# A change to a kernel

A Trainium2 kernel in raw Bass. Each change is traced through the code before it is run; then its result is given, and at the end why.

## The inputs

From the reference program:

~~~python
kernel_name = 'mk_adaln_ffn_d4_seqx_r4_04f6e2'
~~~

The reference program's inputs, by name, type and shape:

~~~text
x: float32 [2, 1024, 256]
itok_B_0_8: int32 [2]
itok_B_0_2: int32 [2]
itok_B_0_30: int32 [2]
itok_B_0_15: int32 [2]
L0_cond_W1: float32 [10, 256, 64]
L0_cond_b1: float32 [10, 64]
L0_cond_W2: float32 [10, 64, 256]
L0_cond_b2: float32 [10, 256]
L0_cond_gamma: float32 [10, 256]
L0_cond_beta: float32 [10, 256]
L0_ffn_Wr: float32 [256, 8]
L0_ffn_br: float32 [8]
L0_ffn_W1: float32 [8, 256, 1024]
L0_ffn_b1: float32 [8, 1024]
L0_ffn_W2: float32 [8, 1024, 256]
L0_ffn_b2: float32 [8, 256]
L1_cond_W1: float32 [256, 64]
L1_cond_b1: float32 [64]
L1_cond_v: float32 [64]
L1_ffn_W1: float32 [8, 256, 1024]
L1_ffn_b1: float32 [8, 1024]
L1_ffn_W2: float32 [8, 1024, 256]
L1_ffn_b2: float32 [8, 256]
L1_ffn_Wr: float32 [256, 8]
L1_ffn_br: float32 [8]
L2_cond_W: float32 [32, 256, 256]
L2_cond_b: float32 [32, 256]
L2_ffn_w_red: float32 [256, 16]
L2_ffn_wg: float32 [8, 16]
L2_ffn_W1: float32 [8, 256, 512]
L2_ffn_b1: float32 [8, 512]
L2_ffn_W2: float32 [8, 512, 256]
L2_ffn_b2: float32 [8, 256]
L3_cond_weight: float32 [16, 256, 256]
L3_cond_bias: float32 [16, 256]
L3_ffn_router_weight: float32 [32, 256]
L3_ffn_e_score_bias: float32 [32]
L3_ffn_gate_up_proj: float32 [32, 256, 256]
L3_ffn_down_proj: float32 [32, 256, 128]
L3_ffn_shared_gate_w: float32 [256, 256]
L3_ffn_shared_up_w: float32 [256, 256]
L3_ffn_shared_down_w: float32 [256, 256]
~~~

## The kernel

This version passes the check below. Parts that the changes do not touch are left out, as marked.

~~~python
import concourse.bass as bass
from concourse import mybir
from contextlib import ExitStack
F32 = mybir.dt.float32
F32R = mybir.dt.float32r
I32 = mybir.dt.int32
ALU = mybir.AluOpType
ACT = mybir.ActivationFunctionType
AX = mybir.AxisListType
P = 128
B, SEQ, D = 2, 1024, 256
NT = B * SEQ // P
TPB = SEQ // P
CH = 512
NC = B * SEQ // CH
TPC = CH // P
KD = D // P
A0 = 64
GR = 16
SUB = 512
FB = SUB // P
LN_EPS = 1e-5
# ... lines 23 to 28 left out
SPARSE = (1, 2)
BT = 256
BTT = BT // P
BLOCKS = B * SEQ // BT + 8
STEPS = BLOCKS // 2
PW = D + 2
def build(nc, t):
    with ExitStack() as ctx:
        def sb(name, shape, dt=F32):
            return ctx.enter_context(nc.sbuf_tensor(name, shape, dt))
        def sem(name):
            return ctx.enter_context(nc.semaphore(name))
        X = sb("x_tok", [P, NT, D])
        Z = sb("z_tok", [P, NT, D])
# ... lines 43 to 56 left out
        HF = sb("hidden_f32", [P, FB, CH])
        HTh = sb("hidden_hi", [P, 2, FB, CH], F32R)
        HTl = sb("hidden_lo", [P, 2, FB, CH], F32R)
        SC = sb("scratch", [P, 8, CH])
        G = sb("gates", [P, NT, E3S + 1])
# ... lines 62 to 69 left out
        Zf = Z[:].rearrange("p t d -> p (t d)")
# ... lines 71 to 80 left out
        MODEi = sb("mode_int", [P, B], I32)
# ... lines 82 to 86 left out
        CB0 = sb("cond0_b1", [A0, B])
        CB1 = sb("cond1_b1", [A0, 1])
        CB3 = sb("cond3_b", [P, B, KD])
        V1 = sb("cond1_v", [A0, 1])
        RW = [GR if L == 2 else 8 if L < 2 else E3 for L in range(4)]
        Rr = [sb(f"router_raw{L}", [P, KD, RW[L]]) for L in range(4)]
        Rh = [sb(f"router_hi{L}", [P, KD, RW[L]], F32R) for L in range(4)]
# ... lines 94 to 100 stand in the diff
        JCi = sb("j_col_int", [P, TPB], I32)
        MD = sb("mode", [P, B, 8])
        TM = sb("tri", [P, 3, P])
        ONE = sb("ones", [P, P])
        PS = ctx.enter_context(nc.psum_tensor("ps", [P, 8, CH], F32))
        RS = SC[:, 7, :]
        DM = W2r[:, 0:B * P].rearrange("p (b j) -> p b j", b=B)
        XTh, XTl = (x[:, 0, :].rearrange("p (b k n) -> p b k n", b=2, k=KD) for x in (W1h, W1l))
        s_x = [sem(f"x_in{c}") for c in range(NC)]
# ... lines 110 to 114 left out
        s_rows = sem("rows_in")
# ... lines 116 to 128 left out
        s_ch = {L: sem(f"cond_h{L}") for L in (0, 1, 3)}
        s_chf = {1: sem("cond_hf1")}
        s_chi = {L: sem(f"cond_hi{L}") for L in (0, 1, 3)}
# ... lines 132 to 137 stand in the diff
        s_z0 = sem("z0_tile")
        s_sc = sem("score_ps")
        s_sc_sb = sem("score_row")
# ... lines 141 to 151 left out
        s_gate = sem("gates")
        s_gt = sem("gates_t_ps")
        s_gts = sem("gates_t")
# ... lines 155 to 202 left out
        s_yb = [sem(f"y_buffer{L}") for L in SPARSE]
        s_blocks = sem("blocks_done")
        s_row = sem("cond2_row")
# ... lines 206 to 211 stand in the diff
        UPI = 2 * NC
        block = ctx.enter_context(nc.Block())
        @block.sync
        def _(sp):
            sp.dma_start(IDS[0:1, 0:8], t["ids"]).then_inc(s_ids, 16)
            for c in range(NC):
                sp.dma_start(X[:, c * TPC:(c + 1) * TPC, :],
                             t["x"].rearrange("b (t p) d -> p (b t) d", p=P)[:, c * TPC:(c + 1) * TPC, :]
                             ).then_inc(s_x[c], 16)
            sp.wait_ge(s_ids, 16)
            lang = [sp.value_load(IDS[0:1, b:b + 1], min_val=0, max_val=9) for b in range(B)]
            for b in range(B):
# ... lines 224 to 229 left out
            for b in range(B):
                sp.dma_start(CB0[:, b:b + 1], t["L0_cond_b1"][bass.ds(lang[b], 1), :].rearrange("o a -> a o")
                             ).then_inc(s_cb0, 16)
            for b in range(B):
                for n, name in enumerate(("L0_cond_b2", "L0_cond_gamma", "L0_cond_beta")):
                    sp.dma_start(HF[:, n, b * D:(b + 1) * D],
                                 t[name][bass.ds(lang[b], 1), :].broadcast_to([P, D])).then_inc(s_rows, 16)
# ... lines 237 to 247 left out
            cat = [sp.value_load(IDS[0:1, 4 + b:5 + b], min_val=0, max_val=31) for b in range(B)]
            emb = [sp.value_load(IDS[0:1, 6 + b:7 + b], min_val=0, max_val=15) for b in range(B)]
            for b in range(B):
# ... lines 251 to 293 left out
            for L in range(4):
# ... lines 295 to 316 left out
                if L in (1, 2):
                    row = cat if L == 1 else emb
                    for b in range(B):
# ... lines 320 to 326 left out
            for c in range(NC):
                sp.dma_start(t["out"].rearrange("b (t p) d -> p (b t) d", p=P)[:, c * TPC:(c + 1) * TPC, :],
                             X[:, c * TPC:(c + 1) * TPC, :]).then_inc(s_out, 16)
            sp.wait_ge(s_out, 16 * NC)
        @block.gpsimd
        def _(gp):
            gp.dma_start(MODEi[:], t["L1_mode"].unsqueeze(0).broadcast_to([P, B])).then_inc(s_mode, 16)
            gp.memset(ident[:], 0.0).then_inc(s_const0, 1)
            gp.memset(TM[:], 1.0).then_inc(s_const0, 1)
            gp.memset(ONE[:], 1.0).then_inc(s_const, 1)
            gp.iota(JCi[:], [[P, TPB]], base=0, channel_multiplier=1).then_inc(s_const, 1)
            gp.iota(IOi[:], [[1, 64]], base=0, channel_multiplier=0).then_inc(s_const, 1)
            gp.wait_ge(s_const0, 2)
            gp.affine_select(out=ident[:], in_=ident[:], compare_op=ALU.not_equal, fill=1.0, base=0,
                             pattern=[[-1, P]], channel_multiplier=1).then_inc(s_const, 1)
            gp.affine_select(out=TM[:, 0, :], in_=TM[:, 0, :], compare_op=ALU.is_ge, fill=0.0, base=0,
                             pattern=[[1, P]], channel_multiplier=-1).then_inc(s_const, 1)
            gp.affine_select(out=TM[:, 1, :], in_=TM[:, 1, :], compare_op=ALU.is_ge, fill=0.0, base=0,
# ... lines 345 to 350 stand in the diff
            gp.wait_ge(s_zero, 1)
# ... lines 352 to 358 stand in the diff
                gp.tensor_tensor(Z[:, n, :], Z[:, n, :], HF[:, 1, b * D:(b + 1) * D], ALU.mult).then_inc(s_pool, 1)
                gp.wait_ge(s_pool, n + 1)
                gp.tensor_tensor(Z[:, n, :], Z[:, n, :], HF[:, 2, b * D:(b + 1) * D], ALU.add).then_inc(s_z0, 1)
            for L in range(2):
                gp.wait_ge(s_slot, L + 1)
                if L == 0:
                    gp.wait_ge(s_zst, 16 * 2 * BLOCKS * BT // (P * NT))
                for n in range(NT):
                    gp.indirect_dma_start(XS, bass.IndirectOffsetOnAxis(ap=SLOT[:, n:n + 1], axis=0),
                                          Z[:, n, :], None).then_inc(s_scat, 16)
                gp.wait_ge(s_scat, 16 * NT * (L + 1))
                gp.wait_ge(s_list, L + 1)
                steps = gp.value_load(BLK[L][0:1, 63:64], min_val=1, max_val=STEPS)
                gp.sem_inc(s_yb[L], 2)
                with gp.Fori(0, STEPS) as i:
                    with gp.If(i < steps):
                        for k in range(2):
                            gp.wait_ge(s_yev[L], BTT * (i * 2 + k + 2))
                            dst = YS.rearrange("(i k t p) d -> i k p t d", k=2, t=BTT, p=P)
                            gp.dma_start(dst[bass.ds(i, 1), k].rearrange("o p t d -> p (o t) d"), YB[:, k]
                                         ).then_inc(s_yst[L][k], 16)
                            gp.wait_ge(s_yst[L][k], i * 16 + 16)
                            gp.sem_inc(s_yb[L], 1)
                gp.sem_inc(s_blocks, 1)
                for n in range(NT):
                    gp.indirect_dma_start(Z[:, n, :], None, YS,
# ... lines 385 to 387 left out
        def _(pe):
            def mm3(out, lh, ll, rh, rl, first, last):
                nc.tensor.matmul(out, lh, rh, start=first, stop=False)
                nc.tensor.matmul(out, lh, rl, start=False, stop=False)
                return nc.tensor.matmul(out, ll, rh, start=False, stop=last)
            def transposes(n, src, ready):
                for c in range(NC):
                    ready(c)
                    for k in range(KD):
# ... lines 397 to 399 left out
                        for j in range(TPC):
                            last = nc.tensor.transpose(PS[:, g % 4, j * P:(j + 1) * P],
                                                       src[:, c * TPC + j, k * P:(k + 1) * P], ident[:])
                        last.then_inc(s_tps, 1)
            def routing(L, wait_feat):
                fh, fl = FEAT[L]
                E = RW[L]
                for n in range(NT):
                    if n % TPC == 0:
                        wait_feat(n // TPC)
                    for k in range(KD):
                        last = mm3(PS[:, 4, n * E:(n + 1) * E], fh[:, k, n * P:(n + 1) * P],
                                   fl[:, k, n * P:(n + 1) * P], Rh[L][:, k, :], Rl[L][:, k, :], k == 0, k == KD - 1)
                last.then_inc(s_lg, 1)
            def bias(L):
# ... lines 415 to 421 stand in the diff
                if L in SPARSE:
                    pe.wait_ge(s_list, L)
                for n in range(NT):
                    if n >= 4:
                        pe.wait_ge(s_bu, NT * L + n - 3)
# ... lines 427 to 433 stand in the diff
                    for f in range(FB):
                        if f == 0 and c == 0:
                            pe.wait_ge(s_wsplit[L], (q + NC) // NC if isinstance(q, int) else q[0] * 2 + u // NC + 1)
                        if not (isinstance(q, int) and q == 0):
                            pe.wait_ge(s_hhi[L], FB * (q[0] * UPI + u - 1) + f + 1)
                        for k in range(KD):
                            w = slice(k * SUB + f * P, k * SUB + (f + 1) * P)
                            last = mm3(PS[:, f, :], W1h[:, s, w], W1l[:, s, w],
                                       fh[:, k, c * CH:(c + 1) * CH], fl[:, k, c * CH:(c + 1) * CH],
                                       k == 0, k == KD - 1)
                        last.then_inc(s_hps[L], 1)
                def output(i, u):
                    s, c = u // NC, u % NC
                    pe.wait_ge(s_hlo[L], FB * (i * UPI + u + 1))
                    for j in range(TPC):
                        pe.wait_ge(s_yfree[L], TPC * (i * UPI + u) + j + 1)
                        for f in range(FB):
                            tok = slice(j * P, (j + 1) * P)
                            w = slice(f * D, (f + 1) * D)
                            last = mm3(PS[:, 4 + j, 0:D], HTh[:, u % 2, f, tok], HTl[:, u % 2, f, tok],
                                       W2h[:, s, w], W2l[:, s, w], f == 0, f == FB - 1)
                        last.then_inc(s_y[L], 1)
                def step(i, final):
                    for u in range(UPI):
                        if not (final and u == UPI - 1):
# ... lines 459 to 464 stand in the diff
                step(steps - 1, True)
            def ranks(L):
                pe.wait_ge(s_oh, L + 1)
# ... lines 468 to 470 left out
            def blocks(L):
                NF = LAYERS[SPARSE[L]][1] // P
                def trans(i, k, par=None):
# ... lines 474 to 477 left out
                    for m in range(KD):
                        for tt in range(BTT):
                            last = nc.tensor.transpose(PS[:, 6 + k, m * BT + tt * P:m * BT + (tt + 1) * P],
                                                       XB[:, k, tt, m * P:(m + 1) * P], ident[:])
                    last.then_inc(s_xps[L], 1)
                def hidden(i, k, first=False):
# ... lines 484 to 486 left out
                    for f in range(NF):
# ... lines 488 to 490 left out
                        for m in range(KD):
                            w = slice((m * NF + f) * P, (m * NF + f + 1) * P)
                            last = mm3(out, WB1h[:, k, w], WB1l[:, k, w], XTh[:, k, m, :], XTl[:, k, m, :],
                                       m == 0, m == KD - 1)
                        last.then_inc(s_hps[SPARSE[L]], 1)
                def output(i, k):
# ... lines 497 to 499 left out
                    for j in range(BTT):
                        pe.wait_ge(s_yev[L], BTT * q + j + 1)
                        for f in range(NF):
                            tok = slice((f % 2) * BT + j * P, (f % 2) * BT + (j + 1) * P)
                            w = slice(f * D, (f + 1) * D)
                            last = mm3(PS[:, 4 + j, 0:D], HTh[:, k, f // 2, tok], HTl[:, k, f // 2, tok],
                                       WB2h[:, k, w], WB2l[:, k, w], f == 0, f == NF - 1)
                        last.then_inc(s_y[SPARSE[L]], 1)
# ... lines 508 to 523 left out
            def ffn3():
                fh, fl = FEAT[3]
                def hidden(i, u, first=False):
# ... lines 527 to 529 left out
                    for g in range(2):
                        if not first:
                            pe.wait_ge(s_hm3, i * UPI + u + 1)
                        for k in range(KD):
                            w = slice(k * D + g * P, k * D + (g + 1) * P)
                            last = mm3(PS[:, 2 * (u % 2) + g, :], W1h[:, s, w], W1l[:, s, w],
                                       fh[:, k, c * CH:(c + 1) * CH], fl[:, k, c * CH:(c + 1) * CH],
                                       k == 0, k == KD - 1)
                        last.then_inc(s_hps[3], 1)
                def output(i, u):
                    s = u // NC
                    pe.wait_ge(s_hlo[3], i * UPI + u + 1)
                    for j in range(TPC):
                        pe.wait_ge(s_yfree[3], YC + TPC * (i * UPI + u - 1) + j + 1)
                        tok = slice(j * P, (j + 1) * P)
# ... lines 545 to 552 left out
                            output(i, u)
                        with pe.If(i + 1 < steps):
                            hidden(i, UPI)
                        output(i, UPI - 1)
# ... lines 557 to 563 stand in the diff
                    pe.wait_ge(s_chi[0], c - 1)
                for k in range(KD):
                    w = slice(b * KD * A0 + k * A0, b * KD * A0 + (k + 1) * A0)
# ... lines 567 to 572 stand in the diff
                    if n >= 2:
                        pe.wait_ge(s_cyf, n - 1)
                    w = slice(256 + b * D, 256 + (b + 1) * D)
                    mm3(PS[:, 6 + n % 2, 0:D], HTh[0:A0, c % 2, 0, j * P:(j + 1) * P],
                        HTl[0:A0, c % 2, 0, j * P:(j + 1) * P], W1h[0:A0, 1, w], W1l[0:A0, 1, w],
                        True, True).then_inc(s_cy, 1)
# ... lines 579 to 586 stand in the diff
                return lambda c: pe.wait_ge(s_yfree[L], 4 + TPC * (NSUB[L] * NC - NC + c + 1))
            transposes("x1", X, tiles_done(0))
            pe.wait_ge(s_csplit[1], 1)
            for c in range(NC):
# ... lines 591 to 593 left out
                for k in range(KD):
                    w = slice(k * A0, (k + 1) * A0)
                    last = mm3(PS[0:A0, 4 + c % 2, :], W1h[:, 1, w], W1l[:, 1, w], TAh[:, k, c * CH:(c + 1) * CH],
                               TAl[:, k, c * CH:(c + 1) * CH], k == 0, k == KD - 1)
                last.then_inc(s_ch[1], 1)
# ... lines 599 to 601 left out
            for n in range(NT):
                nc.tensor.matmul(PS[:, 6, n:n + 1], HF[0:A0, n // TPC, (n % TPC) * P:(n % TPC + 1) * P], V1[:],
                                 start=True, stop=True)
            for c in range(NC):
                last = nc.tensor.matmul(PS[:, c, :], SC[0:A0, 7, 0:P], HF[0:A0, c, :], start=True, stop=True)
            last.then_inc(s_sc, 1)
            pe.wait_ge(s_sc_sb, 1)
            pe.wait_ge(s_xr, NT + 1)
            for b in range(B):
                if b:
                    pe.wait_ge(s_z1, TPB * b)
                for lb in range(TPB):
                    q = b * TPB + lb
                    pe.wait_ge(s_plo, q + 1)
                    for jt in range(TPB):
                        last = mm3(PS[:, jt, 0:PW], HTh[:, q % 2, jt // 4, (jt % 4) * P:(jt % 4 + 1) * P],
                                   HTl[:, q % 2, jt // 4, (jt % 4) * P:(jt % 4 + 1) * P],
                                   XRh[:, q, :], XRl[:, q, :], lb == 0, lb == TPB - 1)
                    last.then_inc(s_pmm, 1)
            pe.wait_ge(s_z1, NT)
            transposes("z1", Z, lambda c: None)
            routing(1, lambda c: pe.wait_ge(s_tlo, TR0["z1"] + KD * (c + 1)))
            ranks(0)
            bias(1)
            blocks(0)
            def linear_cond(L):
                n = f"x{L}"
                transposes(n, X, tiles_done(L - 1))
                pe.wait_ge(s_csplit[L], 1)
                for c in range(NC):
                    b = c // (NC // B)
                    pe.wait_ge(s_tlo, TR0[n] + KD * (c + 1))
                    for m in range(KD):
# ... lines 635 to 637 left out
                        for k in range(KD):
                            w = slice((b * KD + k) * D + m * P, (b * KD + k) * D + (m + 1) * P)
                            last = mm3(PS[:, 4 + g % 4, :], W1h[:, 1, w], W1l[:, 1, w],
                                       TBhv[:, k, c * CH:(c + 1) * CH], TBlv[:, k, c * CH:(c + 1) * CH],
                                       k == 0, k == KD - 1)
                        last.then_inc(s_ch[L], 1)
                pe.wait_ge(s_clo[L], KD * NC)
            transposes("x2", X, tiles_done(1))
            pe.wait_ge(s_csplit[2], 1)
            for n in range(NT):
# ... lines 648 to 651 left out
                for k in range(KD):
                    w = slice((n // TPB * KD + k) * D, (n // TPB * KD + k + 1) * D)
                    last = mm3(PS[:, 4 + n % 4, 0:D], TBhv[:, k, n * P:(n + 1) * P], TBlv[:, k, n * P:(n + 1) * P],
                               W1h[:, 1, w], W1l[:, 1, w], k == 0, k == KD - 1)
                last.then_inc(s_c2y, 1)
            transposes("z2", Z, lambda c: pe.wait_ge(s_z2, TPC * (c + 1)))
            pe.wait_ge(s_tlo, TR0["z2"] + KD * NC)
            for c in range(NC):
                for k in range(KD):
                    last = mm3(PS[0:GR, c, :], Rh[2][:, k, :], Rl[2][:, k, :], TAh[:, k, c * CH:(c + 1) * CH],
                               TAl[:, k, c * CH:(c + 1) * CH], k == 0, k == KD - 1)
            last.then_inc(s_red, 1)
# ... lines 664 to 667 left out
            for n in range(NT):
                last = nc.tensor.matmul(PS[:, 4, n * 8:(n + 1) * 8], HF[0:GR, n // TPC, (n % TPC) * P:(n % TPC + 1) * P],
                                        WGT[:], start=True, stop=True)
            last.then_inc(s_lg, 1)
            ranks(1)
            bias(2)
# ... lines 674 to 681 left out
        def _(act):
            def transposes(n, dst):
                for g in range(KD * NC):
                    c, k = g // KD, g % KD
                    act.wait_ge(s_tps, TR0[n] + g + 1)
                    act.activation(dst[:, k, c * CH:(c + 1) * CH], PS[:, g % 4, :], ACT.Copy).then_inc(s_thi, 1)
            def exps(L, n):
                act.wait_ge(s_sub, L + 1)
                act.activation(SC[:, 1, 0:n], SC[:, 0, 0:n], ACT.Exp).then_inc(s_exp, 1)
# ... lines 691 to 698 stand in the diff
                    s, c = (u // NC), u % NC
                    for f in range(FB):
                        if first:
                            act.wait_ge(s_hps[L], f + 1)
                            b1 = BL[:, f:f + 1]
                        else:
                            act.wait_ge(s_hps[L], FB * (i * UPI + u) + f + 1)
                            act.wait_ge(s_hlo[L], FB * (i * UPI + u - 1) + f + 1)
                            act.wait_ge(s_yfree[L], TPC * (i * UPI + u))
                            b1 = BS[:, s * FB + f:s * FB + f + 1]
                        act.activation(HF[:, f, :], PS[:, f, :], func, bias=b1)
                        act.activation(HTh[:, u % 2, f, :], PS[:, f, :], func, bias=b1).then_inc(s_hhi[L], 1)
                def step(i, final):
                    n = (2 if final else 3) * FB
                    act.wait_ge(s_hhi[L], FB * (i * UPI + 1))
                    act.activation(BS[:, 0:n], BL[:, bass.ds(i * 2 * FB, n)], ACT.Copy).then_inc(s_b1[L], 1)
                    act.wait_ge(s_b1[L], i + 1)
# ... lines 716 to 721 stand in the diff
                step(steps - 1, 1)
            def blocks(L):
                func = LAYERS[SPARSE[L]][2]
# ... lines 725 to 728 left out
                def weights(i, k):
# ... lines 730 to 735 left out
                    act.activation(BB[:, k, 0:NF], B1[SPARSE[L]][:, bass.ds(e * NF, NF)], ACT.Copy).then_inc(s_bb[L], 1)
# ... lines 737 to 739 left out
                    act.activation(WB1h[:, k, 0:N1], ZW[k][0][:, 0:N1], ACT.Copy).then_inc(s_w1hi[L], 1)
                def xt(i, k):
# ... lines 742 to 745 left out
                    act.activation(XTh[:, k].rearrange("p k n -> p (k n)"), PS[:, 6 + k, :], ACT.Copy).then_inc(s_xhi[L], 1)
                def hidden(i, k, first=False):
                    q = i * 2 + k
                    act.wait_ge(s_bb[L], q + 1)
                    for f in range(NF):
# ... lines 751 to 755 left out
                        part = slice((f % 2) * BT, (f % 2 + 1) * BT)
                        ps = PS[:, f % 4, (f // 4) * BT:(f // 4 + 1) * BT]
                        act.activation(HF[:, f // 2, part], ps, func, bias=b1)
                        act.activation(HTh[:, k, f // 2, part], ps, func,
                                       bias=b1).then_inc(s_hhi[SPARSE[L]], 1)
# ... lines 761 to 775 left out
            def ffn3():
                act.wait_ge(s_list3, 1)
                steps = act.value_load(L3G[0:1, 63:64], min_val=1, max_val=STEPS3)
                def unit(i, u):
                    act.wait_ge(s_hps[3], 2 * (i * UPI + u) + 1)
                    act.activation(HF[:, u % 2, :], PS[:, 2 * (u % 2), :], ACT.Silu).then_inc(s_hf3, 1)
                    act.wait_ge(s_hm3, 2 + i * UPI + u + 1)
                    act.wait_ge(s_yfree[3], YC + TPC * (i * UPI + u - 1))
                    act.activation(HTh[:, u % 2, 0, :], HF[:, 2 + u % 2, :], ACT.Copy).then_inc(s_hhi[3], 1)
# ... lines 785 to 789 left out
            act.wait_ge(s_cb0, 16 * B)
            for c in range(NC):
                b = c // (NC // B)
                act.wait_ge(s_ch[0], c + 1)
                if c >= 1:
                    act.wait_ge(s_clo[0], c)
                if c >= 2:
                    act.wait_ge(s_cy, TPC * (c - 1))
# ... lines 798 to 809 stand in the diff
            for c in range(NC):
                act.wait_ge(s_ch[1], c + 1)
                act.activation(HF[0:A0, c, :], PS[0:A0, 4 + c % 2, :], ACT.Tanh, bias=CB1[:, 0:1]).then_inc(s_chf[1], 1)
            act.wait_ge(s_sc, 1)
            act.activation(SM[:, 0, :], PS[:, 6, 0:NT], ACT.Copy)
            act.activation(SC[:, 0:4, :], PS[:, 0:4, :], ACT.Copy).then_inc(s_sc_sb, 1)
            for q in range(NT):
# ... lines 817 to 820 left out
                act.activation(HF[:, 2 * (q % 2):2 * (q % 2) + 2, :], SC[:, 4 + 2 * (q % 2):6 + 2 * (q % 2), :],
# ... lines 822 to 824 left out
                if q % TPB == TPB - 1:
                    b = q // TPB
                    act.wait_ge(s_den, b + 1)
                    for jt in range(TPB):
                        n = b * TPB + jt
                        act.activation(Z[:, n, :], PS[:, jt, 0:D], ACT.Copy, scale=SM[:, 2, n:n + 1]).then_inc(s_z1, 1)
            transposes("z1", TAh)
            exps(1, NT * 8)
            gates_t(1)
            blocks(0)
            def linear_cond(L):
                transposes(f"x{L}", TBhv)
                CB = CB3
                for g in range(KD * NC):
# ... lines 839 to 842 left out
                    act.activation(HF[:, g % 4, :], PS[:, 4 + g % 4, :], ACT.Identity, bias=CB[:, c // 2, m:m + 1])
                    act.activation(TAh[:, m, c * CH:(c + 1) * CH], PS[:, 4 + g % 4, :], ACT.Identity,
                                   bias=CB[:, c // 2, m:m + 1]).then_inc(s_chi[L], 1)
# ... lines 846 to 848 left out
            act.activation(HF[0:GR, :, :], PS[0:GR, 0:4, :], ACT.Copy).then_inc(s_reds, 1)
            act.wait_ge(s_ss, 1)
            act.activation(SM[0:8, 4, 0:1], SM[0:8, 4, 0:1], ACT.Sqrt).then_inc(s_sq, 1)
            exps(2, NT * 8)
            gates_t(2)
# ... lines 854 to 858 left out
        def _(dve):
            steps_done = [0]
            def link(ins):
                steps_done[0] += 1
                ins.then_inc(s_dve, 1)
                dve.wait_ge(s_dve, steps_done[0])
            def lo(out, full, hi):
                return nc.vector.tensor_tensor(out, full, hi.bitcast(F32), ALU.subtract)
# ... lines 867 to 871 left out
            def cond_split(L, loads, parts):
                dve.wait_ge(s_craw[L], 16 * loads)
                for rows, cols in parts:
                    link(nc.vector.tensor_copy(W1h[0:rows, 1, cols], W1r[0:rows, cols]))
                    last = lo(W1l[0:rows, 1, cols], W1r[0:rows, cols], W1h[0:rows, 1, cols])
                    link(last)
                dve.sem_inc(s_csplit[L], 1)
            def split_into(L, buf, s, after):
                n1, n2 = (KD * SUB, FB * D) if L < 3 else (KD * D, D)
                dve.wait_ge(s_wraw[L], s * 32 + 32)
                if after is not None:
                    dve.wait_ge(s_yfree[L], TPC + after)
                nc.vector.tensor_copy(W1h[:, buf, 0:n1], W1r[:, 0:n1]).then_inc(s_whi[L], 1)
                nc.vector.tensor_copy(W2h[:, buf, 0:n2], W2r[:, 0:n2]).then_inc(s_whi[L], 1)
                dve.wait_ge(s_whi[L], s * 2 + 1)
                lo(W1l[:, buf, 0:n1], W1r[:, 0:n1], W1h[:, buf, 0:n1])
                dve.wait_ge(s_whi[L], s * 2 + 2)
                lo(W2l[:, buf, 0:n2], W2r[:, 0:n2], W2h[:, buf, 0:n2]).then_inc(s_wsplit[L], 1)
            def softmax(L, E, meanwhile=None):
                lg = SC[:, 0, 0:NT * E].rearrange("p (t e) -> p t e", e=E)
                pr = SC[:, 1, 0:NT * E].rearrange("p (t e) -> p t e", e=E)
                ps = PS[:, 4, 0:NT * E].rearrange("p (t e) -> p t e", e=E)
                dve.wait_ge(s_lg, L + 1)
                if L < 2:
                    link(nc.vector.tensor_tensor(lg, ps, BR[L][:].unsqueeze(1).broadcast_to([P, NT, E]), ALU.add))
                else:
                    link(nc.vector.tensor_copy(lg, ps))
                link(nc.vector.tensor_reduce(SM[:, 5, :], lg, axis=AX.X, op=ALU.max))
                nc.vector.tensor_tensor(lg, lg, SM[:, 5, :].unsqueeze(2).broadcast_to([P, NT, E]),
                                        ALU.subtract).then_inc(s_sub, 1)
# ... lines 902 to 905 left out
                link(nc.vector.tensor_reduce(SM[:, 6, :], pr, axis=AX.X, op=ALU.add))
                link(nc.vector.reciprocal(SM[:, 7, :], SM[:, 6, :]))
                return lg, pr
            def bc(col, E):
                return col.unsqueeze(2).broadcast_to([P, NT, E])
            def running(E):
                link(nc.vector.memset(RS, 1.0))
                link(nc.vector.memset(RS.rearrange("p (t e) -> p t e", e=E)[:, :, 0:1], 0.0))
                link(nc.vector.tensor_tensor_scan(SC[:, 3, 0:NT * E], RS[:, 0:NT * E], SC[:, 2, 0:NT * E],
                                                  0.0, ALU.mult, ALU.add))
            def top1(L):
# ... lines 917 to 924 left out
                link(nc.vector.tensor_tensor(pr, pr, bc(SM[:, 7, :], 8), ALU.mult))
                nc.vector.tensor_tensor(G[:, :, 0:8], run, pr, ALU.mult).then_inc(s_gate, 1)
            def order(L):
# ... lines 928 to 942 left out
                link(nc.vector.tensor_reduce(own, cmp, axis=AX.X, op=ALU.add))
                link(nc.vector.tensor_tensor_scan(upto, ONE[:, 0:8], own, 0.0, ALU.mult, ALU.add))
                link(nc.vector.tensor_tensor(own, upto, own, ALU.subtract))
                link(nc.vector.tensor_tensor(off, cum, tot, ALU.subtract))
# ... lines 947 to 951 left out
                link(nc.vector.tensor_reduce(SLOTf[:], tmp, axis=AX.X, op=ALU.add))
# ... lines 953 to 959 left out
                link(nc.vector.tensor_reduce(exp, hit, axis=AX.X, op=ALU.add))
# ... lines 961 to 964 left out
                link(nc.vector.tensor_reduce(exp[:, 0:1], even[0:1], axis=AX.X, op=ALU.add))
                nc.vector.tensor_copy(BLK[L][:, 63:64], exp[:, 0:1]).then_inc(s_list, 1)
                dve.wait_ge(s_gate, SPARSE[L] + 1)
                link(nc.vector.tensor_reduce(SM[:, 1, :], G[:, :, 0:8], axis=AX.X, op=ALU.add))
            def blocks(L):
# ... lines 970 to 986 left out
                def lows(q, k, pairs):
                    for f in pairs:
                        dve.wait_ge(s_hhi[SPARSE[L]], NF * q + 2 * f + 2)
                        lo(HTl[:, k, f, :], HF[:, f, :], HTh[:, k, f, :]).then_inc(s_hlo[SPARSE[L]], 1)
# ... lines 991 to 1023 left out
            def add_back(L, n0, dh, dl):
                for c in range(NC + 1):
                    if c < NC:
                        dve.wait_ge(s_gath[c], 16 * TPC * (L + 1))
                        for n in range(c * TPC, (c + 1) * TPC):
                            nc.vector.scalar_tensor_tensor(X[:, n, :], Z[:, n, :], SM[:, 1, n:n + 1], X[:, n, :],
                                                           ALU.mult, ALU.add).then_inc(s_add, 1)
                    if c:
                        transposes(n0, dh, dl, c - 1)
            def bias(L):
# ... lines 1034 to 1040 stand in the diff
                        lo(HTl[:, u % 2, f, :], HF[:, f, :], HTh[:, u % 2, f, :]).then_inc(s_hlo[L], 1)
                def gated(i, u):
                    c, s = u % NC, u // NC
                    e = (i if L < 2 else i * 2 + s)
                    for j in range(TPC):
                        n = c * TPC + j
                        dve.wait_ge(s_y[L], TPC * (i * UPI + u) + j + 1)
                        nc.vector.scalar_tensor_tensor(X[:, n, :], PS[:, 4 + j, 0:D], G[:, n, bass.ds(e, 1)],
                                                       X[:, n, :], ALU.mult, ALU.add).then_inc(s_yfree[L], 1)
                def step(i, final):
                    for u in range(UPI):
                        if not (final and u == UPI - 1):
                            lows(i, u + 1)
                        gated(i, u)
                        if u == 0:
# ... lines 1056 to 1064 stand in the diff
                step(steps - 1, True)
            def ffn3():
                def mid(i, u):
                    dve.wait_ge(s_hf3, i * UPI + u + 1)
                    dve.wait_ge(s_hps[3], 2 * (i * UPI + u) + 2)
                    nc.vector.tensor_tensor(HF[:, 2 + u % 2, :], HF[:, u % 2, :], PS[:, 2 * (u % 2) + 1, :],
                                            ALU.mult).then_inc(s_hm3, 1)
                    dve.wait_ge(s_hhi[3], i * UPI + u + 1)
                    lo(HTl[:, u % 2, 0, :], HF[:, 2 + u % 2, :], HTh[:, u % 2, 0, :]).then_inc(s_hlo[3], 1)
                steps = dve.value_load(L3G[0:1, 63:64], min_val=1, max_val=STEPS3)
                def gated(i, u, e):
                    c = u % NC
                    for j in range(TPC):
                        n = c * TPC + j
                        dve.wait_ge(s_y[3], TPC * (i * UPI + u) + j + 1)
                        nc.vector.scalar_tensor_tensor(X[:, n, :], PS[:, 4 + j, 0:D], G[:, n, bass.ds(e, 1)],
                                                       X[:, n, :], ALU.mult, ALU.add).then_inc(s_yfree[3], 1)
                split_into(3, 0, 0, None)
# ... lines 1083 to 1085 left out
                with dve.Fori(0, STEPS3) as i:
                    with dve.If(i < steps):
                        for s in range(2):
                            e = dve.value_load(L3G[0:1, bass.ds(i * 2 + s, 1)], min_val=0, max_val=E3S)
                            for u in range(s * NC, (s + 1) * NC):
# ... lines 1091 to 1096 left out
                                if u == 0:
                                    split_into(3, 1, i * 2 + 1, YC - TPC + TPC * UPI * i)
                                if u == NC:
                                    with dve.If(i + 1 < steps):
                                        split_into(3, 0, i * 2 + 2, YC - TPC + TPC * (UPI * i + NC))
                dve.drain().then_inc(s_done3, 1)
            dve.wait_ge(s_const, 7)
            link(nc.vector.tensor_copy(IO[:], IOi[:]))
            link(nc.vector.memset(RS16[:], 1.0))
# ... lines 1106 to 1135 stand in the diff
            link(nc.vector.tensor_tensor(pr, pr, bc(SM[:, 7, :], 8), ALU.mult))
            before = SC[:, 2, 0:NT * 8].rearrange("p (t e) -> p t e", e=8)
            term = SC[:, 3, 0:NT * 8].rearrange("p (t e) -> p t e", e=8)
            link(nc.vector.memset(before, 0.0))
# ... lines 1140 to 1147 left out
                link(nc.vector.tensor_tensor(term, term, pj.broadcast_to([P, NT, 8]), ALU.mult))
                link(nc.vector.tensor_tensor(before, before, term, ALU.add))
            link(nc.vector.tensor_tensor(term, before, pr, ALU.add))
# ... lines 1151 to 1158 stand in the diff
            transposes("x1", TAh, TAl)
            for n in range(NT):
                dve.wait_ge(s_act, n + 1)
                lo(XRl[:, n, 0:D], X[:, n, :], XRh[:, n, 0:D]).then_inc(s_xr, 1)
# ... lines 1163 to 1175 left out
            for b in range(B):
# ... lines 1177 to 1181 left out
                cnt = SM[:, 3, b * TPB:(b + 1) * TPB]
                tmp = SM[:, 4, b * TPB:(b + 1) * TPB]
# ... lines 1184 to 1190 left out
            for b in range(B):
                m = [MD[:, b, k:k + 1] for k in range(8)]
                cols = SM[:, 0, b * TPB:(b + 1) * TPB]
                sl = SM[:, 5, b * TPB:(b + 1) * TPB]
                su = SM[:, 6, b * TPB:(b + 1) * TPB]
# ... lines 1196 to 1198 left out
                pre, suf, oth = (Z[:, 4 * k:4 * k + 4, :].rearrange("p a c -> p (a c)") for k in range(3))
# ... lines 1200 to 1209 left out
            for b in range(B):
                cols = SM[:, 0, b * TPB:(b + 1) * TPB]
                sl = SM[:, 5, b * TPB:(b + 1) * TPB]
                su = SM[:, 6, b * TPB:(b + 1) * TPB]
                row = SC[:, 2 * b:2 * b + 2, :].rearrange("p a c -> p (a c)")
                for lb in range(TPB):
                    q = b * TPB + lb
# ... lines 1217 to 1219 left out
                    diag = slice(lb * P, (lb + 1) * P)
# ... lines 1221 to 1223 left out
                    if lb < TPB - 1:
# ... lines 1225 to 1229 left out
                    if lb:
                        pooled_lo = q - 1
                        dve.wait_ge(s_phi, pooled_lo + 1)
                        lo(HTl[:, pooled_lo % 2, 0:2, :], HF[:, 2 * (pooled_lo % 2):2 * (pooled_lo % 2) + 2, :],
                           HTh[:, pooled_lo % 2, 0:2, :]).then_inc(s_plo, 1)
                q = b * TPB + TPB - 1
                dve.wait_ge(s_phi, q + 1)
                lo(HTl[:, q % 2, 0:2, :], HF[:, 2 * (q % 2):2 * (q % 2) + 2, :], HTh[:, q % 2, 0:2, :]).then_inc(s_plo, 1)
                dve.wait_ge(s_pmm, q + 1)
                bs = slice(b * TPB, (b + 1) * TPB)
                link(nc.vector.tensor_tensor(SM[:, 4, bs], PS[:, :, D], SM[:, 3, bs], ALU.mult))
                nc.vector.reciprocal(SM[:, 2, bs], SM[:, 4, bs]).then_inc(s_den, 1)
# ... lines 1242 to 1244 left out
            bias(1)
            blocks(0)
            def linear_cond(L):
                cond_split(L, B, [(P, slice(0, B * KD * D))])
                add_back(1, f"x{L}", TBhv, TBlv)
                for g in range(KD * NC):
                    c, m = g // KD, g % KD
                    dve.wait_ge(s_chi[L], g + 1)
                    lo(TAl[:, m, c * CH:(c + 1) * CH], HF[:, g % 4, :], TAh[:, m, c * CH:(c + 1) * CH]).then_inc(s_clo[L], 1)
            link(nc.vector.tensor_tensor(WG[:, GR:2 * GR], WG[:, 0:GR], WG[:, 0:GR], ALU.mult))
            nc.vector.tensor_reduce(SM[0:8, 4, 0:1], WG[:, GR:2 * GR], axis=AX.X, op=ALU.add).then_inc(s_ss, 1)
            cond_split(2, B, [(P, slice(0, B * KD * D))])
            add_back(0, "x2", TBhv, TBlv)
            dve.wait_ge(s_row, 16 * B)
            for n in range(NT):
                dve.wait_ge(s_c2y, n + 1)
                b = n // TPB
                nc.vector.tensor_tensor(Z[:, n, :], PS[:, 4 + n % 4, 0:D], W2r[:, b * D:(b + 1) * D],
# ... lines 1263 to 1265 left out
            link(nc.vector.tensor_scalar(SM[0:8, 4, 1:2], SM[0:8, 4, 0:1], 1e-4, None, ALU.max))
            link(nc.vector.reciprocal(SM[0:8, 4, 2:3], SM[0:8, 4, 1:2]))
            nc.vector.tensor_scalar(WG[:, 2 * GR:3 * GR], WG[:, 0:GR], SM[0:8, 4, 2:3], None, ALU.mult).then_inc(s_wgn, 1)
# ... lines 1269 to 1272 left out
            bias(2)
# ... lines 1274 to 1276 left out
            link(nc.vector.tensor_tensor(pr, pr, bc(SM[:, 7, :], E3), ALU.mult))
            link(nc.vector.tensor_tensor(lg, pr, BR[3][:].unsqueeze(1).broadcast_to([P, NT, E3]), ALU.add))
            for n in range(NT):
                last = nc.vector.max(SC[:, 4, n * 8:(n + 1) * 8], lg[:, n, :])
            link(last)
# ... lines 1282 to 1287 left out
            link(nc.vector.tensor_reduce(SM[:, 5, :], gt, axis=AX.X, op=ALU.add))
            running(E3)
            link(nc.vector.tensor_tensor(run, run, bc(SM[:, 5, :], E3), ALU.add))
            link(nc.vector.scalar_tensor_tensor(run, run, float(TOP_K), eq, ALU.is_le, ALU.mult))
            link(nc.vector.tensor_tensor(run, run, gt, ALU.add))
            nc.vector.tensor_reduce(SC[:, 6, 0:E3], run.rearrange("p t e -> p e t"), axis=AX.X,
# ... lines 1294 to 1296 left out
            link(nc.vector.tensor_reduce(SM[:, 5, :], run, axis=AX.X, op=ALU.add))
            link(nc.vector.tensor_scalar(SM[:, 6, :], SM[:, 5, :], 1e-12, None, ALU.max))
            link(nc.vector.reciprocal(SM[:, 7, :], SM[:, 6, :]))
            link(nc.vector.tensor_tensor(G[:, :, 0:E3], run, bc(SM[:, 7, :], E3), ALU.mult))
# ... lines 1301 to 1305 left out
            hit = Z[0:1, 0:5, :].rearrange("p a c -> p (a c)")[:, 0:E3S * E3].rearrange("p (i e) -> p i e", e=E3)
# ... lines 1307 to 1310 left out
            link(nc.vector.tensor_tensor(place, place, used, ALU.subtract))
# ... lines 1312 to 1316 left out
            link(nc.vector.tensor_reduce(wl, hit, axis=AX.X, op=ALU.add))
# ... lines 1318 to 1324 left out
            link(nc.vector.tensor_reduce(num, val[:, 0:STEPS3], axis=AX.X, op=ALU.add))
# ... lines 1326 to 1328 left out
def kernel(**inputs):
# ... lines 1330 to 1341 left out
    for L, (E, F, _) in enumerate(LAYERS):
        w1, w2 = a[f"L{L}_ffn_W1"], a[f"L{L}_ffn_W2"]
        if L in SPARSE:
            ins[f"L{L}_w1"] = w1.reshape(E, KD, P, F).transpose(0, 2, 1, 3).reshape(E, P, KD * F)
            ins[f"L{L}_w2"] = w2.reshape(E, F // P, P, D).transpose(0, 2, 1, 3).reshape(E, P, F // P * D)
            ins[f"L{L}_b1_t"] = a[f"L{L}_ffn_b1"].reshape(E * F // P, P).T
            continue
        ins[f"L{L}_w1"] = w1.reshape(E, KD, P, F // SUB, SUB).transpose(0, 3, 2, 1, 4).reshape(-1, P, KD * SUB)
        ins[f"L{L}_w2"] = w2.reshape(E, F // SUB, FB, P, D).transpose(0, 1, 3, 2, 4).reshape(-1, P, FB * D)
        ins[f"L{L}_b1_t"] = a[f"L{L}_ffn_b1"].reshape(E * F // P, P).T
# ... lines 1352 to 1364 left out
    tensors["out"] = nc.dram_tensor("out_x", (B, SEQ, D), F32, kind="ExternalOutput").ap()
# ... lines 1366 to 1368 left out
~~~

## The check

Each version is built for the chip and then run in the instruction-level simulator with its race detector on. The run must end, and the outputs must be finite and agree with the reference within bounds. A version can fail by a data race, a semaphore race, a deadlock, NaN or inf, wrong values, a read of memory that it has not written, or a refusal by the build. The simulator fills memory that was never written with NaN and refuses most reads of bytes that still belong to an earlier tile.

## Change 1, to the kernel above

~~~diff
--- before.py
+++ after.py
@@ -94,7 +94,7 @@
         Rl = [sb(f"router_lo{L}", [P, KD, RW[L]], F32R) for L in range(4)]
         WG = sb("wg", [8, 3 * GR])
         WGT = sb("wg_t", [GR, 8])
-        ST = sb("stats", [P, 6])
+        ST = sb("stats", [P, 2, 6])
         MV = sb("mean_var", [P, NT, 2])
         SM = sb("small", [P, 8, NT])
         JC = sb("j_col", [P, TPB])
@@ -132,6 +132,9 @@
         s_clo = {L: sem(f"cond_lo{L}") for L in (0, 1, 3)}
         s_cy = sem("cond0_y")
         s_cyf = sem("cond0_y_used")
+        s_xb2 = sem("x_plus_b2")
+        s_stat = sem("ln_stats")
+        s_aggr = sem("ln_mean_var")
         s_var = sem("ln_var")
         s_std = sem("ln_std")
         s_norm = sem("ln_norm")
@@ -206,6 +209,7 @@
         s_out = sem("out_stored")
         NSUB = [LAYERS[L][0] * LAYERS[L][1] // SUB for L in range(3)]
         NSUB.append(E3S)
+        GTB = [4, 0, 0]
         FEAT = [(TBhv, TBlv), (TAh, TAl), (TAh, TAl), (TAh, TAl)]
         YC = 2 * TPC
         STEPS3 = E3S // 2
@@ -345,6 +349,11 @@
                              pattern=[[-1, P]], channel_multiplier=1).then_inc(s_const, 1)
             gp.affine_select(out=TM[:, 2, :], in_=TM[:, 2, :], compare_op=ALU.not_equal, fill=0.0, base=0,
                              pattern=[[-1, P]], channel_multiplier=1).then_inc(s_const, 1)
+            gp.wait_ge(s_rows, 16 * 3 * B)
+            for n in range(NT):
+                if n % TPC == 0:
+                    gp.wait_ge(s_x[n // TPC], 16)
+                gp.tensor_tensor(Z[:, n, :], X[:, n, :], HF[:, 0, n // TPB * D:(n // TPB + 1) * D], ALU.add).then_inc(s_xb2, 1)
             zeros = SC[:].rearrange("p a c -> p (a c)")
             gp.memset(zeros, 0.0).then_inc(s_zero, 1)
             gp.wait_ge(s_small, 16 * N_SMALL)
@@ -352,7 +361,6 @@
             for dst in (XS[0:BLOCKS * BT], YS):
                 for k in range(BLOCKS * BT // (P * NT)):
                     gp.dma_start(dst.rearrange("(k p r) d -> k p (r d)", p=P, r=NT)[k], zeros).then_inc(s_zst, 16)
-            gp.wait_ge(s_rows, 16 * 3 * B)
             for n in range(NT):
                 b = n // TPB
                 gp.wait_ge(s_norm, n + 1)
@@ -415,7 +423,7 @@
                 E = LAYERS[L][0]
                 pe.wait_ge(s_gate, L + 1)
                 for n in range(NT):
-                    last = nc.tensor.transpose(PS[0:E, n // TPC, (n % TPC) * P:(n % TPC + 1) * P],
+                    last = nc.tensor.transpose(PS[0:E, GTB[L] + n // TPC, (n % TPC) * P:(n % TPC + 1) * P],
                                                G[:, n, 0:E], ident[:])
                 last.then_inc(s_gt, 1)
                 pe.wait_ge(s_gts, L + 1)
@@ -427,7 +435,7 @@
                     nc.tensor.matmul(PS[:, 4 + n % 4, 0:D], SC[0:E, 4 + n // TPC, (n % TPC) * P:(n % TPC + 1) * P],
                                      B2[L][:], start=True, stop=True).then_inc(s_by, 1)
                 pe.wait_ge(s_bu, NT * L + NT)
-            def ffn(L):
+            def ffn(L, gates):
                 fh, fl = FEAT[L]
                 def hidden(q, u):
                     s, c = (u // NC) % 2, u % NC
@@ -459,6 +467,7 @@
                             hidden((i,), u + 1)
                         output(i, u)
                 hidden(0, 0)
+                gates()
                 steps = NSUB[L] // 2
                 with pe.Fori(0, steps - 1) as i:
                     step(i, False)
@@ -557,7 +566,7 @@
             pe.wait_ge(s_const, 7)
             transposes("x0", X, lambda c: pe.wait_ge(s_x[c], 16))
             pe.wait_ge(s_csplit[0], 1)
-            for c in range(NC):
+            def adapter_hidden(c):
                 b = c // (NC // B)
                 pe.wait_ge(s_tlo, TR0["x0"] + KD * (c + 1))
                 if c >= 2:
@@ -567,6 +576,11 @@
                     last = mm3(PS[0:A0, 4 + c % 2, :], W1h[:, 1, w], W1l[:, 1, w], TAh[:, k, c * CH:(c + 1) * CH],
                                TAl[:, k, c * CH:(c + 1) * CH], k == 0, k == KD - 1)
                 last.then_inc(s_ch[0], 1)
+            adapter_hidden(0)
+            for c in range(NC):
+                b = c // (NC // B)
+                if c + 1 < NC:
+                    adapter_hidden(c + 1)
                 pe.wait_ge(s_clo[0], c + 1)
                 for j in range(TPC):
                     n = c * TPC + j
@@ -579,8 +593,7 @@
             transposes("z0", Z, lambda c: pe.wait_ge(s_z0, TPC * (c + 1)))
             pe.wait_ge(s_rsplit, 4)
             routing(0, lambda c: pe.wait_ge(s_tlo, TR0["z0"] + KD * (c + 1)))
-            bias(0)
-            ffn(0)
+            ffn(0, lambda: bias(0))
             def tiles_done(L):
                 if L in SPARSE:
                     return lambda c: pe.wait_ge(s_add, NT * (L - 1) + TPC * (c + 1))
@@ -691,8 +704,8 @@
             def gates_t(L):
                 E = LAYERS[L][0]
                 act.wait_ge(s_gt, L + 1)
-                act.activation(SC[0:E, 4:8, :], PS[0:E, 0:4, :], ACT.Copy).then_inc(s_gts, 1)
-            def ffn(L):
+                act.activation(SC[0:E, 4:8, :], PS[0:E, GTB[L]:GTB[L] + 4, :], ACT.Copy).then_inc(s_gts, 1)
+            def ffn(L, gates):
                 func = LAYERS[L][2]
                 BL = B1[L]
                 def unit(i, u, first=False):
@@ -716,6 +729,7 @@
                     for u in range(1, UPI + 1 - final):
                         unit(i, u)
                 unit(0, 0, True)
+                gates()
                 steps = NSUB[L] // 2
                 with act.Fori(0, steps - 1) as i:
                     step(i, 0)
@@ -798,12 +812,13 @@
                 act.activation(HF[0:A0, 3, :], PS[0:A0, 4 + c % 2, :], ACT.Relu, bias=CB0[:, b:b + 1])
                 act.activation(HTh[0:A0, c % 2, 0, :], PS[0:A0, 4 + c % 2, :], ACT.Relu,
                                bias=CB0[:, b:b + 1]).then_inc(s_chi[0], 1)
-            act.wait_ge(s_var, 1)
-            act.activation(SM[:, 0, :], SM[:, 0, :], ACT.Sqrt).then_inc(s_std, 1)
+                if c >= 2:
+                    act.wait_ge(s_var, c - 1)
+                    half = slice((c - 2) * TPB, (c - 1) * TPB)
+                    act.activation(SM[:, 0, half], SM[:, 0, half], ACT.Sqrt).then_inc(s_std, 1)
             transposes("z0", TBhv)
             exps(0, NT * 8)
-            gates_t(0)
-            ffn(0)
+            ffn(0, lambda: gates_t(0))
             transposes("x1", TAh)
             for n in range(NT):
                 act.activation(XRh[:, n, 0:D], X[:, n, :], ACT.Copy).then_inc(s_act, 1)
@@ -1034,7 +1049,7 @@
                 for n in range(NT):
                     dve.wait_ge(s_by, NT * L + n + 1)
                     nc.vector.tensor_tensor(X[:, n, :], PS[:, 4 + n % 4, 0:D], X[:, n, :], ALU.add).then_inc(s_bu, 1)
-            def ffn(L):
+            def ffn(L, gates):
                 def lows(i, u, first=False):
                     for f in range(FB):
                         dve.wait_ge(s_hhi[L], f + 1 if first else FB * (i * UPI + u) + f + 1)
@@ -1056,9 +1071,9 @@
                             split_into(L, 1, i * 2 + 1, TPC * UPI * i)
                         if u == 4 and not final:
                             split_into(L, 0, i * 2 + 2, TPC * (UPI * i + NC))
-                split_into(L, 0, 0, None)
                 dve.sem_inc(s_yfree[L], TPC)
                 lows(0, 0, True)
+                gates()
                 steps = NSUB[L] // 2
                 with dve.Fori(0, steps - 1) as i:
                     step(i, False)
@@ -1106,30 +1121,47 @@
             link(nc.vector.memset(RS16[:].rearrange("p (e t) -> p e t", t=NT)[:, :, 0:1], 0.0))
             cond_split(0, 2 * B, [(P, slice(0, 256)), (A0, slice(256, 256 + B * D))])
             transposes("x0", TAh, TAl)
-            for c in range(NC):
-                b = c // (NC // B)
+            def adapter_lo(c):
                 dve.wait_ge(s_chi[0], c + 1)
                 lo(HTl[0:A0, c % 2, 0, :], HF[0:A0, 3, :], HTh[0:A0, c % 2, 0, :]).then_inc(s_clo[0], 1)
-                for j in range(TPC):
-                    n = c * TPC + j
+            def variances(b):
+                bs = slice(b * TPB, (b + 1) * TPB)
+                dve.wait_ge(s_aggr, (b + 1) * TPB)
+                nc.vector.tensor_scalar(SM[:, 0, bs], MV[:, bs, 1], LN_EPS, None, ALU.add).then_inc(s_var, 1)
+            def norm(b):
+                bs = slice(b * TPB, (b + 1) * TPB)
+                dve.wait_ge(s_std, b + 1)
+                link(nc.vector.reciprocal(SM[:, 1, bs], SM[:, 0, bs]))
+                for n in range(b * TPB, (b + 1) * TPB):
+                    nc.vector.tensor_scalar(Z[:, n, :], Z[:, n, :], MV[:, n, 0:1], SM[:, 1, n:n + 1],
+                                            ALU.subtract, ALU.mult).then_inc(s_norm, 1)
+            adapter_lo(0)
+            for n in range(NT + 2):
+                if n < NT:
                     dve.wait_ge(s_cy, n + 1)
-                    nc.vector.tensor_tensor(Z[:, n, :], PS[:, 6 + n % 2, 0:D], X[:, n, :], ALU.add).then_inc(s_cyf, 1)
-                    if n == 0:
-                        dve.wait_ge(s_rows, 16 * 3 * B)
-                    dve.wait_ge(s_cyf, n + 1)
-                    link(nc.vector.tensor_tensor(Z[:, n, :], Z[:, n, :], HF[:, 0, b * D:(b + 1) * D], ALU.add))
-                    link(nc.vector.bn_stats(ST[:], Z[:, n, :]))
-                    link(nc.vector.bn_aggr(MV[:, n, :], ST[:]))
-            nc.vector.tensor_scalar(SM[:, 0, :], MV[:, :, 1], LN_EPS, None, ALU.add).then_inc(s_var, 1)
+                    dve.wait_ge(s_xb2, n + 1)
+                    nc.vector.tensor_tensor(Z[:, n, :], PS[:, 6 + n % 2, 0:D], Z[:, n, :], ALU.add).then_inc(s_cyf, 1)
+                if 1 <= n <= NT:
+                    dve.wait_ge(s_cyf, n)
+                    if n >= 3:
+                        dve.wait_ge(s_aggr, n - 2)
+                    nc.vector.bn_stats(ST[:, (n - 1) % 2, :], Z[:, n - 1, :]).then_inc(s_stat, 1)
+                if n >= 2:
+                    dve.wait_ge(s_stat, n - 1)
+                    nc.vector.bn_aggr(MV[:, n - 2, :], ST[:, n % 2, :]).then_inc(s_aggr, 1)
+                if n == TPB + 1:
+                    variances(0)
+                if n % TPC == 1 and n // TPC + 1 < NC:
+                    adapter_lo(n // TPC + 1)
+                if n == TPB + TPC:
+                    norm(0)
+            variances(1)
             dve.wait_ge(s_small, 16 * N_SMALL)
             for L in range(4):
                 link(nc.vector.tensor_copy(Rh[L][:], Rr[L][:]))
                 lo(Rl[L][:], Rr[L][:], Rh[L][:]).then_inc(s_rsplit, 1)
-            dve.wait_ge(s_std, 1)
-            link(nc.vector.reciprocal(SM[:, 1, :], SM[:, 0, :]))
-            for n in range(NT):
-                nc.vector.tensor_scalar(Z[:, n, :], Z[:, n, :], MV[:, n, 0:1], SM[:, 1, n:n + 1],
-                                        ALU.subtract, ALU.mult).then_inc(s_norm, 1)
+            split_into(0, 0, 0, None)
+            norm(1)
             transposes("z0", TBhv, TBlv)
             dve.wait_ge(s_zst, 16 * 2 * BLOCKS * BT // (P * NT))
             lg, pr = softmax(0, 8)
@@ -1151,8 +1183,7 @@
             link(nc.vector.tensor_single_scalar(term, term, TOP_P, ALU.is_lt))
             link(nc.vector.scalar_tensor_tensor(term, before, 0.0, term, ALU.is_equal, ALU.max))
             nc.vector.tensor_tensor(G[:, :, 0:8], term, pr, ALU.mult).then_inc(s_gate, 1)
-            bias(0)
-            ffn(0)
+            ffn(0, lambda: bias(0))
             cond_split(1, 1, [(P, slice(0, KD * A0))])
             link(nc.vector.tensor_copy(SC[0:A0, 7, 0:P], V1[:].broadcast_to([A0, P])))
             dve.sem_inc(s_clo[1], 1)
~~~

### Trace

1. Hunks in order.
 - `ST` becomes [P, 2, 6].
 - Semaphores `s_xb2`, `s_stat`, `s_aggr` are added.
 - `GTB = [4, 0, 0]` is added.
 - GpSimd: the `s_rows` wait moves up, and a new loop writes `Z[:, n] = X + HF[:, 0]`, incrementing `s_xb2`.
 - PE: gate transposes go to banks `GTB[L]+n//TPC`; `ffn` takes `gates` and calls it after `hidden(0, 0)`; `adapter_hidden` (banks 4, 5) is issued one chunk ahead; `bias(0)` moves into `ffn`.
 - ACT: `gates_t` reads `GTB[L]` banks; `gates()` follows `unit(0, 0, True)`; Sqrt is done in halves inside the adapter loop.
 - DVE: `split_into(0, 0, 0, None)` moves before `norm(1)`; the adapter loop is pipelined; variances and norm go by halves; `bias(0)` follows `lows`.

2. New GpSimd loop. Operands are X, HF and Z, all SBUF, legal since the Trainium skill's PSUM page bars GpSimd only from PSUM. Bytes: `HF[:, 0, b*256:(b+1)*256]` fits CH=512 for b=0,1, written by the sync DMAs on `s_rows`; the wait is 16*3*2=96, matching 6 DMAs. X is covered by `s_x[n // TPC]` at n=0,4,8,12. DVE reads Z[n] after `wait_ge(s_xb2, n + 1)`. The loop waits only on loads, so it ties into no compute cycle in the printed lines. DVE dropped its own `s_rows` wait, but it no longer reads HF row 0. The later GpSimd multiply and add read rows 1 and 2 on the queue whose `s_rows` wait came earlier. Closed.

3. Adapter on PE and ACT. PE order: hidden 0, hidden 1, outputs n=0..3, hidden 2, outputs 4..7, hidden 3, outputs 8..11, outputs 12..15. Does hidden(2) overwrite bank 4 under ACT? `pe.wait_ge(s_chi[0], c - 1)` gives 1, and that increment rides the second ACT read of chunk 0. For c=3 it is 2, chunk 1, bank 5. ACT's HTh slot c%2 at c=2 waits `s_cy` ≥ 4, at c=3 ≥ 8: the outputs of chunk c-2 are complete. The single HF row 3 is guarded by `s_clo[0]` ≥ c. HTl at c=2 is written after `s_chi` ≥ 3, which follows that same `s_cy` wait. Output banks 6+n%2 wait `s_cyf` ≥ n-1, so the add of n-2 has finished. No collision arises.

4. DVE loop, first trips.
 - n=0: waits `s_cy` 1, `s_xb2` 1, then adds.
 - n=1: add Z[1]; `s_cyf` ≥ 1; stats of tile 0 into slot 0; `adapter_lo(1)`, needing `s_chi` 2. ACT chunk 1 needs `s_ch` 2, issued by PE ahead of outputs 0, and `s_clo` 1 from `adapter_lo(0)`.
 - n=2: stats of tile 1 in slot 1; `s_stat` ≥ 1; aggr tile 0 from slot 0.
 - n=3: stats of tile 2 in slot 0 wait `s_aggr` ≥ 1, so slot 0 is drained. Then aggr tile 1 from slot 1 after `s_stat` ≥ 2.
 The same-engine read-after-write hazard that the Trainium skill's VectorE page warns of is met by a semaphore at each link.

5. Middle trips: can DVE, PE and ACT wait in a ring? n=5: `s_cy` ≥ 6 needs `s_clo` 2, given at n=1; hidden(2) precedes outputs 4 and needs `s_chi` 1. Then `adapter_lo(2)` needs ACT chunk 2: `s_ch` 3, `s_clo` 2, `s_cy` 4, all available. n=9: `s_cy` ≥ 10 needs `s_clo` 3, given at n=5. `variances(0)` needs `s_aggr` 8; aggr tile 7 is issued in this same trip just before it. Next `adapter_lo(3)` needs ACT chunk 3, which sits behind `act.wait_ge(s_var, 1)`; that increment comes from `variances(0)` one line earlier in DVE order. So the order of those two lines matters and is right. Hidden(3) needs `s_chi` 2, given. n=12: `norm(0)` needs `s_std` 1, from ACT after chunk 2. n=13: 13//4+1=4 is not below NC, so no fifth low. The ring is open.

6. Last trips. n=16 takes stats of tile 15, n=17 aggr of tile 15. `variances(1)` then waits `s_aggr` 16 and gives `s_var` 2; ACT at c=3 waits exactly 2 and takes `SM[:, 0, 8:16]`. By then chunk 3's `s_chi` was already incremented, so DVE cannot be held by it. `norm(1)` waits `s_std` 2. Halves 0:8 and 8:16 are disjoint. MV tiles 0..7 are ordered by `s_aggr` 8, and `reciprocal` is linked before use. `norm` counts: 8+8=16 `s_norm`, in index order, as GpSimd's `n + 1` expects.

7. Early `norm(0)` writes Z[0..7], so GpSimd may rewrite those while DVE still handles Z[12..15]; the tiles are disjoint. GpSimd's earlier write of Z[n] reached DVE through `s_xb2`, and its next access waits `s_norm`.

8. The moved `split_into(0, 0, 0, None)` writes W1h/W1l/W2h/W2l buffer 0. The adapter matmuls use buffer 1 (`W1h[0:A0, 1, w]`), and XTh aliases buffer 0 only in later blocks. It reads W1r and W2r behind `s_wraw[0]` ≥ 32. Could the sync load wait for something after `norm(1)`? The sync lines issuing it are left out; nothing printed says so. DM in W2r belongs to layer 1. The count stays s=0, so `s_whi` and `s_wsplit` are unchanged.

9. `ffn(0, ...)`. PE `hidden(0, 0)` waits `s_wsplit` 1, then writes banks 0..3. The z0 transposes there were read before `s_tlo` reached its total, awaited in `routing`. ACT overwrites HF rows 0..3 only after `s_hps`, behind `s_z0`, hence behind GpSimd's last gamma and beta reads. The gate transposes now must avoid banks 0..3, which ACT is reading: they go to 4+n//4 = 4..7. Bank 4 held logits; DVE's read precedes `s_gate`, which `bias` awaits. ACT reads 4:8 by `GTB[0]`, matching; B2 matmuls into 4..7 wait `s_gts`. Layers 1 and 2 keep 0.

10. Order ring at that point: DVE gives `s_gate`, then `lows` waits `s_hhi` 1..4. ACT does `exps`, unit 0, then `gates_t`. PE does hidden, then gates. Unit 0 needs only PE hidden, gates need `s_gate`, DVE bias needs `s_by`; each is reachable. Next, `hidden((i,), 1)` waits `s_hhi`, with `s_yfree` preset by TPC as before. SC rows 4..7 are free of the zero DMAs, since DVE waited `s_zst` before softmax.

11. `ST` grows by 24 bytes per partition, and three semaphores are added; the semaphore total cannot be formed. The riskiest access is ACT's chunk 3 behind `s_var`, closed by `variances(0)` preceding `adapter_lo(3)` at n=9; next is gate transposes beside hidden(0,0), closed by `GTB[0] = 4`. No fault is found, so the forecast is a pass, with the omitted sync lines as the remaining doubt.

Verdict before the run: it passes the check (chance of passing: 85 in 100).

### Result

The version passed the check.

## Why change 1 passed

A near version deadlocked:

~~~text
DeadlockException: Deadlock detected!
simulate(): machine quiescent with 20 timeline(s) still parked — deadlock:
  core 0 I-1051: parked on SemWait { wait: SyncWait { sync_type: semaphore, id: 133, ant_name: Some("cond_lo0"), wait_mode: sem_ge_imm, wait_value: Some(4), wait_reg: None }, receive_overhead_ns: 12 }
  core 0 I-4944: parked on SemWait { wait: SyncWait { sync_type: semaphore, id: 141, ant_name: Some("ln_var"), wait_mode: sem_ge_imm, wait_value: Some(1), wait_reg: None }, receive_overhead_ns: 8 }
[cut]
~~~

From that version to this one:

~~~diff
--- before.py
+++ after.py
@@ -1150,8 +1150,8 @@
                     dve.wait_ge(s_stat, n - 1)
                     nc.vector.bn_aggr(MV[:, n - 2, :], ST[:, n % 2, :]).then_inc(s_aggr, 1)
+                if n == TPB + 1:
+                    variances(0)
                 if n % TPC == 1 and n // TPC + 1 < NC:
                     adapter_lo(n // TPC + 1)
-                if n == TPB + 1:
-                    variances(0)
                 if n == TPB + TPC:
                     norm(0)
~~~

The easiest place to break was the DVE trip n = 9, where two conditions hold at once: `n == TPB + 1`, and `n % TPC == 1` with 9 // 4 + 1 = 3 < NC. `variances(0)` must come before `adapter_lo(3)`, and here it does.

`adapter_lo(3)` waits for `s_chi[0]` ≥ 4, which ACT gives in chunk 3. ACT reaches chunk 3 only after chunk 2's `act.wait_ge(s_var, c - 1)`, a wait for 1. Only `variances(0)` gives that 1. It needs `s_aggr` ≥ 8, and the eighth increment comes from the `bn_aggr` of tile 7, issued earlier in the same trip, so `variances(0)` needs nothing from chunk 3.

The near version called `adapter_lo(3)` first. DVE then waited on ACT's chunk 3, and ACT waited on a `variances(0)` that stood behind DVE's wait. The message fits: I-4944 is parked on `ln_var` ≥ 1, ACT's wait. I-1051 is parked on `cond_lo0` ≥ 4, which is PE's `pe.wait_ge(s_clo[0], c + 1)` at c = 3, starved because `adapter_lo(3)` never finishes. DVE's own wait is likely among the lines cut.

The rule comes from the code: each engine's stream stops at an unmet wait, so the increment that would meet it must not stand behind it.

On a chip. No chip run of this version is shown, and a pass in the simulator leaves that open.

The trace in hindsight. The forecast was right. Step 5 decided it: it placed `adapter_lo(3)` at n = 9, saw chunk 3 "behind `act.wait_ge(s_var, 1)`", and found the increment one line earlier in DVE order. The near version's deadlock confirms that this order matters. Step 8 rested on left-out lines for the sync loads that feed `split_into(0, 0, 0, None)`, and its remark that `DM` belongs to layer 1 rests on uses that are not printed. The pass settles the load doubt for the simulator: the moved split neither hung nor raced there.

To carry over. When a loop is software-pipelined across engines and two calls fall in the same trip, check for each call which increment it waits on, and whether another engine must first pass a wait that only the other call satisfies.
